# A change to a kernel

A Trainium2 kernel in raw Bass. Each change is traced through the code before it is run; then its result is given, and at the end why.

## The inputs

From the reference program:

~~~python
kernel_name = 'mk_macaron_d1_jaxref_r8_2dbc9f'
~~~

The reference program's inputs, by name, type and shape:

~~~text
L0_attn_q: float32 [2, 512, 512]
L0_attn_w_qkv: float32 [6144, 512]
L0_attn_w_dense: float32 [512, 4096]
L0_ffn_gate_w: float32 [16, 512]
L0_ffn_w_gate_up: float32 [16, 256, 512]
L0_ffn_w_down: float32 [16, 512, 128]
L0_ffn_shared_w_gate_up: float32 [1024, 512]
L0_ffn_shared_w_down: float32 [512, 512]
~~~

## The kernel

This version passes the check below. Parts that the changes do not touch are left out, as marked.

~~~python
from contextlib import ExitStack
from collections import namedtuple
import concourse.bass as bass
from concourse import mybir
F32 = mybir.dt.float32
F32R = mybir.dt.float32r
U32 = mybir.dt.uint32
I32 = mybir.dt.int32
ALU = mybir.AluOpType
ACT = mybir.ActivationFunctionType
AX_X = mybir.AxisListType.X
P = 128
BATCH, SEQ, HID = 2, 512, 512
TOK = BATCH * SEQ
TT = TOK // P
HC = HID // P
# ... lines 17 to 27 left out
DOWN_AT = {s: DOWN_ORDER.index(s) for s in DOWN_ORDER}
# ... lines 29 to 32 left out
FW = GU + HID
KV, G, D = 8, 4, 128
ST = SEQ // P
SCORE_SCALE = float(D) ** -0.5
MASKED = -1.0e30
EPS = 1e-5
TRI = [P * i * (i + 1) // 2 for i in range(ST + 1)]
COL = [0, 512, 896, 1152]
PARTS = ((0, 0), (0, 1), (1, 0))
PRODUCTS = ("a11", "s2", "s3", "a22", "a12", "s1", "s4")
WEIGHT = {"a11": "b11", "s2": "t2", "s3": "t3", "a22": "t4", "a12": "b21", "s1": "t1", "s4": "b22"}
# ... lines 44 to 55 stand in the diff
        def sb(name, shape, dt, stack=keep):
            return stack.enter_context(nc.sbuf_tensor(name, shape, dt))
        def pair(name, shape, stack=keep):
            return [sb(f"{name}_hi", shape, F32R, stack), sb(f"{name}_lo", shape, F32R, stack)]
        def sem(name):
            return keep.enter_context(nc.semaphore(name))
        def sems(prefix, names):
            return namedtuple("Sems", names)(*[sem(f"{prefix}_{n}") for n in names.split()])
        bank = [keep.enter_context(nc.psum_tensor(f"bank{i}", [P, 512], F32)) for i in range(8)]
        x = sb("x", [P, TT, HID], F32)
        xnT = pair("xnT", [P, HC, TOK])
# ... lines 67 to 72 left out
        idle = sb("idle", [P, ST], F32)
# ... lines 74 to 80 left out
        earlier = sb("earlier", [P, NEXP, NEXP], F32)
# ... lines 82 to 86 left out
        with ExitStack() as st:
            experts = sb("experts", [P, NEXP * FW], F32, st)
            xn = sb("xn", [P, TT, HID], F32, st)
            wgu = pair("wgu", [P, HC, 2, INTER], st)
            wdn = pair("wdn", [P, HID], st)
            with ExitStack() as sub:
                raw_w = [sb(f"raw_w{p}", [P, FW], F32, sub) for p in (1, 0)][::-1]
                sg = [sb(f"sg{p}", [P, 512], F32, sub) for p in range(2)]
                ab = [pair(f"ab{p}", [P, 512], sub) for p in range(2)]
# ... lines 96 to 113 left out
            with ExitStack() as sub:
                xT = [pair("xT0", [P, HC, P], sub)]
                tfront = pair("tfront", [P, FRONT], sub)
                sb("held", [P, 4 * HID], F32, sub)
                tback = [None, pair("tback1", [P, GU - FRONT], sub)]
                xT.append(pair("xT1", [P, HC, P], sub))
                tback[0] = pair("tback0", [P, GU - FRONT], sub)
                hT = sb("hT", [P, P], F32, sub)
                ht = sb("ht", [P, INTER], F32, sub)
            with ExitStack() as sub:
                sb("late_pad", [P, 2 * FW + 6 * 512], F32, sub)
                wdn_late = pair("wdn_late", [P, HID], sub)
        with ExitStack() as st:
            raw_q = sb("raw_q", [P, G, HC, D], F32, st)
            raw_kv = sb("raw_kv", [P, 2, HC, D], F32, st)
            raw_d = sb("raw_d", [P, G, HID], F32, st)
            with ExitStack() as sub:
                yg = sb("yg", [P, TT, 2, HID], F32, sub)
            left1 = {i: pair(f"left1_{i}", [P, 2 * P], st) for i in PRODUCTS}
            first_o = sb("first_o", [P, SEQ], F32, st)
            pT = pair("pT", [P, COL[ST - 1]], st)
            o_diff = sb("o_diff", [P, 2 * P], F32, st)
            sp_ = [sb(f"scores{p}", [P, TRI[ST]], F32, st) for p in range(2)]
            wqs = [pair(f"wqs{r}", [P, HC, D], st) for r in range(G)]
            wks = pair("wks", [P, HC, D], st)
            wvs = pair("wvs", [P, HC, D], st)
            right = {i: pair(f"right_{i}", [P, 2, HID // 2], st) for i in ("b11", "t2", "t3", "t1")}
            kT = [pair("kT0", [P, SEQ], st), None]
            qT = pair("qT", [P, SEQ], st)
            kT[1] = pair("kT1", [P, SEQ], st)
            left0 = [{}, {}]
            def left_block(i, parities):
                block = pair(f"left0_{i}_{len(parities)}{parities[0]}", [P, 2 * P], st)
                for b in parities:
                    left0[b][i] = block
            for i in ("a22", "s3"):
                left_block(i, (0, 1))
            for i in ("a12", "s1", "s4"):
                left_block(i, (0,))
            for i in ("a11", "s2"):
# ... lines 154 to 160 stand in the diff
            v_last = [sb(f"v_last{b}", [P, D], F32, st) for b in range(2)]
            pT_last = sb("pT_last", [P, P], F32, st)
            nmax = [sb(f"nmax{p}", [P, ST], F32, st) for p in range(2)]
            psumr = [sb(f"psumr{p}", [P, ST], F32, st) for p in range(2)]
            pinv = [sb(f"pinv{p}", [P, ST], F32, st) for p in range(2)]
            for i in ("t4", "b21", "b22"):
                right[i] = pair(f"right_{i}", [P, 2, HID // 2], st)
# ... lines 168 to 174 stand in the diff
        consts = sems("consts", "mem ident below earlier counts fold ranks zero causal0 causal")
        NORMS = 3
        norm = [sems(f"norm{n}", "var root mul transposed hi lo") for n in range(NORMS)]
        norm_chain = sem("norm_chain")
# ... lines 179 to 182 left out
        ffn = [sems(f"ffn{n}", "gu_hi gu_lo dn_hi dn_lo g_mm u_mm silu mul act_hi act_lo d_mm added")
               for n in range(2)]
        moe = [sems(f"moe{n}", "weights x_mm x_out gu_mm silu mul h_mm h_out y_mm y_out added")
# ... lines 186 to 190 left out
        att = sems("att", "w_hi w_lo proj_mm proj_hi proj_out s_mm masked exp inv normed t_mm t_hi t_lo "
                          "pv_mm o_mm added v_first left_hi left_lo left_sum right_hi right_lo right_sum")
        stored = sem("stored")
        def wait(eng, s, value):
            if isinstance(value, int) and value <= 0:
                return
            eng.wait_ge(s, value)
        ones_f = experts[:, (NEXP - 1) * FW + HID:(NEXP - 1) * FW + HID + P]
        below_f = experts[:, (NEXP - 1) * FW + HID + P:(NEXP - 1) * FW + HID + 2 * P]
        block = keep.enter_context(nc.Block())
        def ab_of(s):
            return ab[0 if s == SLOTS - 1 else s % 2]
        def down_weights(e):
            return wdn_late if e == NSH - 1 else wdn
# ... lines 205 to 211 stand in the diff
            word = eng.value_load(tile_w[0:1, bass.ds(it, 1)], min_val=0, max_val=NEXP ** (RING + 2) - 1)
            at = [(word >> 4 * k & NEXP - 1) * FW for k in range(RING + 2)]
            if not loads:
                return at, None
# ... lines 216 to 221 left out
        def exists(s, first, last):
            return first <= s <= last if isinstance(s, int) else True
        def att_slots(eng, slot):
            for k in range(8):
                slot(0, k)
            with eng.Fori(1, KV - 1) as g:
                for k in range(8):
                    slot(g, k)
            for k in range(8 + 1):
                slot(KV - 1, k)
        def att_tail(slot, first, last):
            for k in range(8 + first, 8 + last + 1):
                slot(KV - 1, k)
        UNITS = KV * BATCH * G
        def products(g, k):
            u = 8 * g + k
            if isinstance(u, int) and u > UNITS:
                done = NP * (2 * KV - 1)
                if u == UNITS + 1:
                    return [(i, done + LAST.index(i), bank[LAST_BANK[i]]) for i in LAST]
                return []
            if not exists(u, 5, UNITS):
                return []
            first = 2 * ((k - 5) % 4)
            done = 2 * NP * (g + k // 8) + DONE[k % 8]
            return [(i, done + n, bank[0 if isinstance(u, int) and u >= UNITS - 1 and i in ("s1", "s4") else 2])
                    for n, i in enumerate(PRODUCTS[first:first + 2])]
        def quad_of(g, k):
            return 2 * g + (k - 5) // 4
        def left(i, head_pair, b):
            return left1[i] if head_pair else left0[b][i]
        def last_read(i, g, k, head_pair):
            quad = 2 * g + (k - 1) // 4
            b = (k - 1) // 4 % 2
            back = 1 if head_pair or left0[0][i] is left0[1][i] else 2
            return NP * (quad - back) + PRODUCTS.index(i) + 1
        def evacuated(g, k):
            quad, r = 2 * g + k // 4, k % 4
            if r == 0:
                return att.left_lo, 2 * NP * (quad - 1) + NP + 1
            if r == 1:
                return att.left_sum, 2 * len(SUMS) * quad
            if r == 2:
                return att.left_lo, 2 * NP * quad + 1
            return att.left_sum, 2 * len(SUMS) * quad + len(SUMS)
        PROJ_AHEAD = 4
        QPOS = (0, 1, 3, 5)
        def qpos(u, r, among=QPOS):
            return r if isinstance(u, int) and u >= UNITS - G else among[r]
        XPOS = (None, 2, 4, 6)
        def first_cuts(cut, first=0, last=2 + G):
            flat = "p c d -> p (c d)"
            for n, (w, raw) in enumerate([(wks, raw_kv[:, 0]), (wvs, raw_kv[:, 1])]
# ... lines 275 to 289 left out
        def _(sp):
# ... lines 291 to 309 left out
            def feed_forward(n):
# ... lines 311 to 321 left out
                if n == 1:
                    sp.wait_ge(att.o_mm, 2 * KV * NP)
# ... lines 324 to 376 left out
            with sp.Fori(1, KV) as g:
# ... lines 378 to 381 left out
                wait(sp, att.right_hi, NP * g)
                wait(sp, att.right_lo, NP * g)
                sp.dma_start(raw_d[:], wd[bass.ds(g, 1)].rearrange("a p r h -> (a p) r h")).then_inc(loaded.d, 16)
            feed_forward(1)
            for t in range(TT):
                sp.wait_ge(ffn[1].added, HALF * BEFORE + t + 1)
# ... lines 388 to 390 left out
        def _(pool):
            nc.gpsimd.memset(experts[:, (NEXP - 1) * FW:(NEXP - 1) * FW + HID], 0.0).then_inc(consts.zero, 1)
# ... lines 393 to 410 left out
            def low_gu(n, e):
                pool.wait_ge(ffn[n].gu_hi, e + 1)
                nc.gpsimd.tensor_tensor(wgu[1][:].rearrange("p c k i -> p (c k i)"), raw_w[e % 2][:, 0:GU],
                                        wgu[0][:].bitcast(F32).rearrange("p c k i -> p (c k i)"),
                                        ALU.subtract).then_inc(ffn[n].gu_lo, 1)
            def low_dn(n, e):
                pool.wait_ge(ffn[n].dn_hi, e + 1)
                nc.gpsimd.tensor_tensor(wdn[1][:], raw_w[e % 2][:, GU:FW], wdn[0][:].bitcast(F32),
                                        ALU.subtract).then_inc(ffn[n].dn_lo, 1)
            def routed(n):
                base = n * TILES
                def back(par, at, count):
                    pool.wait_ge(tile_part.back_hi, base + count)
                    nc.gpsimd.tensor_tensor(tback[par][1][:], experts[:, bass.ds(at + FRONT, GU - FRONT)],
                                            tback[par][0][:].bitcast(F32),
                                            ALU.subtract).then_inc(tile_part.back_lo, 1)
# ... lines 427 to 438 left out
            def feed_forward(n):
# ... lines 440 to 453 left out
                for t in range(TT):
# ... lines 455 to 459 left out
                    if n == 0 and t == HALF + 1:
                        pool.wait_ge(moe[n].added, 2 * HALF)
# ... lines 462 to 475 left out
            def rights(g, k):
                def low(i):
                    n = RIGHT.index(i)
                    pool.wait_ge(att.right_hi, NP * g + n + 1)
                    if i in ("t1", "t2", "t3", "t4"):
                        pool.wait_ge(att.right_sum, 4 * g + ("t1", "t3", "t2", "t4").index(i) + 1)
                    nc.gpsimd.tensor_tensor(right[i][1][:], raw_b[i], right[i][0][:].bitcast(F32),
                                            ALU.subtract).then_inc(att.right_lo, 1)
                def combined(i, a, b):
                    nc.gpsimd.tensor_tensor(raw_b[i], raw_b[a], raw_b[b], ALU.subtract).then_inc(att.right_sum, 1)
                if k == 2:
# ... lines 487 to 503 stand in the diff
                nc.gpsimd.tensor_tensor(lo, raw, hi.bitcast(F32), ALU.subtract).then_inc(att.w_lo, 1)
            feed_forward(0)
            pool.wait_ge(ffn[0].act_lo, SLOTS)
            first_cuts(low_part, G)
# ... lines 508 to 514 left out
        def _(act):
# ... lines 516 to 609 left out
            def attention():
                def high_parts(g, k):
                    u = 8 * g + k
                    if k == 3 and exists(u, 0, UNITS - 9):
                        act.wait_ge(loaded.kv, 16 * (g + 2))
                        act.wait_ge(att.proj_mm, PROJ_AHEAD + 7 * (2 * g) + XPOS[2] + 1)
# ... lines 616 to 622 stand in the diff
                    if i == "b11":
                        act.wait_ge(loaded.d, 16 * (g + 1))
                    if i in ("t1", "t2", "t3", "t4"):
                        act.wait_ge(att.right_sum, 4 * g + ("t1", "t3", "t2", "t4").index(i) + 1)
                    used = {w: n for n, w in enumerate(WEIGHT[p] for p in PRODUCTS)}[i]
                    wait(act, att.o_mm, NP * (2 * g - 1) + used + 1)
                    nc.scalar.activation(right[i][0][:], raw_b[i], ACT.Copy).then_inc(att.right_hi, 1)
                def left_hi(g, k, i, src):
                    head_pair, b = ((k - 1) // 2) % 2, (k - 1) // 4 % 2
                    quad = 2 * g + (k - 1) // 4
                    if i in SUMS:
                        act.wait_ge(att.left_sum, len(SUMS) * (2 * quad + head_pair) + SUMS.index(i) + 1)
                    wait(act, att.o_mm, last_read(i, g, k, head_pair))
                    nc.scalar.activation(left(i, head_pair, b)[0][:], src, ACT.Copy).then_inc(att.left_hi, 1)
                def heads(g, k):
                    u = 8 * g + k
                    act.wait_ge(att.pv_mm, u)
                    if k % 2:
                        wait(act, att.left_lo, NP * (4 * g + k // 2))
                        nc.scalar.activation(first_o[:], bank[1][:], ACT.Copy)
                        left_hi(g, k, "a11", bank[1][:, 0:2 * P])
# ... lines 644 to 652 stand in the diff
                        wait(act, att.pv_mm, u)
                    if n == 2:
                        nc.scalar.activation(pT_last[:], bank[b][:, hi_col - lo_col:hi_col - lo_col + P], ACT.Copy)
                    nc.scalar.activation(pT[0][:, lo_col:hi_col], bank[b][:, 0:hi_col - lo_col],
                                         ACT.Copy).then_inc(att.t_hi, 1)
                def query(src):
                    nc.scalar.activation(q_first[:], src[:, 0:P], ACT.Copy)
                    nc.scalar.activation(qT[0][:, P:], src[:, P:], ACT.Copy).then_inc(att.proj_hi, 1)
# ... lines 661 to 663 left out
                def value(b):
                    nc.scalar.activation(v_last[b][:], bank[0][:, 3 * P:], ACT.Copy)
                    nc.scalar.activation(vv[b][0][:, 0:3, :].rearrange("p c d -> p (c d)"), bank[0][:, 0:3 * P],
                                         ACT.Copy).then_inc(att.proj_hi, 1)
                def slot(g, k):
                    u, par, r, b = 8 * g + k, k % 2, k % 4, (k // 4) % 2
                    quad = 2 * g + k // 4
# ... lines 671 to 673 left out
                    if isinstance(u, int) and u == 0:
                        act.wait_ge(att.s_mm, 3)
                        query(bank[2])
                    if exists(u, 0, UNITS - 1):
                        for n, i in enumerate((3, 2, 0, 1)):
# ... lines 679 to 682 left out
                    if r in (1, 3) and exists(u, 3, UNITS + 1):
                        left_hi(g, k - 1, "s4", first_o[:, 0:2 * P])
                    if exists(u, 1, UNITS):
                        turned_hi(u - 1, 2, COL[2], COL[3], 6)
                    if isinstance(u, int) and u == 0:
                        act.wait_ge(att.proj_mm, PROJ_AHEAD + 2)
                        key(1)
                    elif exists(u, 0, UNITS - 2):
                        turns = XPOS[1] if isinstance(u, int) and u == 1 else qpos(u, r)
                        act.wait_ge(att.proj_mm, PROJ_AHEAD + 7 * quad + turns + 1)
                        query(bank[0])
                    if isinstance(u, int) and u == UNITS:
# ... lines 695 to 697 left out
                    if r in (1, 3) and exists(u, 2, UNITS - 5):
                        act.wait_ge(att.proj_mm, PROJ_AHEAD + 7 * quad + XPOS[r] + 1)
# ... lines 700 to 718 left out
            def feed_forward(n):
                if n == 0:
                    roots(2 * n, 0)
                if n == 1:
                    turned_norm(2 * n, 0)
                    act.wait_ge(att.o_mm, NP * (2 * KV - 1) + 1)
# ... lines 725 to 760 left out
        def _(dve):
            def statistics(n, h):
# ... lines 763 to 769 left out
                if n == 1:
                    dve.wait_ge(ffn[0].added, HALF * (BEFORE + 1 + h))
                if n == 2:
                    dve.wait_ge(att.added, NP * (2 * KV - 1 + h))
# ... lines 774 to 799 left out
            def turned_norm(n, h):
                s = norm[n]
                for t in range(HALF * h, HALF * h + HALF):
                    dve.wait_ge(s.hi, t + 1)
                    nc.vector.tensor_tensor(xnT[1][:, :, t * P:(t + 1) * P],
                                            bank[norm_bank(n, t)][:].rearrange("p (c t) -> p c t", c=HC),
                                            xnT[0][:, :, t * P:(t + 1) * P].bitcast(F32),
                                            ALU.subtract).then_inc(s.lo, 1)
            def router(n):
# ... lines 809 to 829 left out
                nc.vector.tensor_tensor(below_top[:], top8[:, :, 1], top8[:, :, 0], ALU.subtract).then_inc(s.sub, 1)
# ... lines 831 to 865 left out
            def low_gu(n, e):
                dve.wait_ge(ffn[n].gu_hi, e + 1)
                nc.vector.tensor_tensor(wgu[1][:].rearrange("p c k i -> p (c k i)"), raw_w[e % 2][:, 0:GU],
                                        wgu[0][:].bitcast(F32).rearrange("p c k i -> p (c k i)"),
                                        ALU.subtract).then_inc(ffn[n].gu_lo, 1)
            def low_dn(n, e):
                dve.wait_ge(ffn[n].dn_hi, e + 1)
                w = down_weights(e)
                nc.vector.tensor_tensor(w[1][:], raw_w[e % 2][:, GU:FW], w[0][:].bitcast(F32),
                                        ALU.subtract).then_inc(ffn[n].dn_lo, 1)
            def add_down(n, s):
                f = ffn[n]
                for t in range(HALF):
                    tile = HALF * (s % 2) + t
                    dve.wait_ge(f.d_mm, HALF * DOWN_AT[s] + t + 1)
                    if s < BEFORE:
                        wait(dve, f.added, HALF * (s - 2) + t + 1)
                    else:
                        dve.wait_ge(moe[n].added, 8 * (s % 2) + 4 * (t // 2) + 3 + t % 2)
                    nc.vector.scalar_tensor_tensor(out=x[:, tile, :], in0=bank[4 + t][:], scalar=0.5,
                                                   in1=x[:, tile, :], op0=ALU.mult, op1=ALU.add).then_inc(f.added, 1)
# ... lines 887 to 891 left out
            def low(n, s):
                f = ffn[n]
                dve.wait_ge(f.act_hi, s + 1)
                nc.vector.tensor_tensor(ab_of(s)[1][:], sg[s % 2][:], ab_of(s)[0][:].bitcast(F32),
                                        ALU.subtract).then_inc(f.act_lo, 1)
# ... lines 897 to 908 left out
            def routed(n):
                m = moe[n]
                base = n * TILES
                def turned(par, count):
                    dve.wait_ge(m.x_out, count)
                    nc.vector.tensor_tensor(xT[par][1][:].rearrange("p c t -> p (c t)"), bank[2 + par][:],
                                            xT[par][0][:].bitcast(F32).rearrange("p c t -> p (c t)"),
                                            ALU.subtract).then_inc(tile_part.x_lo, 1)
                def front(at, count):
                    dve.wait_ge(tile_part.front_hi, base + count)
                    nc.vector.tensor_tensor(tfront[1][:], experts[:, bass.ds(at, FRONT)],
                                            tfront[0][:].bitcast(F32), ALU.subtract).then_inc(tile_part.front_lo, 1)
# ... lines 921 to 944 left out
            def combine(n, t):
                for m in range(2):
                    for tile in (t, t + 1):
                        if m == 0:
                            dve.wait_ge(gathered[tile], 2 * 16 * (n + 1))
                            dve.wait_ge(ffn[n].added, HALF * BEFORE)
                        wait(dve, moe[n].added, 2 * t + 2 * m - 1 + tile - t)
                        nc.vector.scalar_tensor_tensor(out=x[:, tile, :], in0=yg[:, tile, m, :],
                                                       scalar=wtop[:, tile, m:m + 1], in1=x[:, tile, :],
                                                       op0=ALU.mult, op1=ALU.add).then_inc(moe[n].added, 1)
            def attention():
                def turned_lo(u, n, lo_col, hi_col, b):
                    dve.wait_ge(att.t_hi, 3 * u + n + 1)
                    nc.vector.tensor_tensor(pT[1][:, lo_col:hi_col], bank[b][:, 0:hi_col - lo_col],
                                            pT[0][:, lo_col:hi_col].bitcast(F32), ALU.subtract).then_inc(att.t_lo, 1)
                def low(dst, src, hi, s):
                    nc.vector.tensor_tensor(dst, src, hi.bitcast(F32), ALU.subtract).then_inc(s, 1)
                def add_product(product, b):
                    i, before, o_bank = product
                    half, c = BLOCK[i]
                    part = x[:, 4 * b + 2 * half:4 * b + 2 * half + 2, c * (HID // 2):(c + 1) * (HID // 2)]
                    dve.wait_ge(att.o_mm, before + 1)
                    if isinstance(before, int) and before >= NP * (2 * KV - 1):
                        for p in [p for p in LAST[:LAST.index(i)] if BLOCK[p] == BLOCK[i]][-1:]:
                            dve.wait_ge(att.added, NP * (2 * KV - 1) + LAST.index(p) + 1)
                    nc.vector.tensor_tensor(part, o_bank[:].rearrange("p (t c) -> p t c", t=2), part,
                                            ALU.add).then_inc(att.added, 1)
                def left_lo(g, k, i, src):
                    head_pair, b = ((k - 1) // 2) % 2, (k - 1) // 4 % 2
                    quad = 2 * g + (k - 1) // 4
                    dve.wait_ge(att.left_hi, NP * (2 * quad + head_pair) + LEFT.index(i) + 1)
                    if i in SUMS:
                        dve.wait_ge(att.left_sum, len(SUMS) * (2 * quad + head_pair) + SUMS.index(i) + 1)
                    block = left(i, head_pair, b)
                    nc.vector.tensor_tensor(block[1][:], src, block[0][:].bitcast(F32),
                                            ALU.subtract).then_inc(att.left_lo, 1)
                def left_sum(dst, a, z, op):
                    nc.vector.tensor_tensor(dst, a, z, op).then_inc(att.left_sum, 1)
                def heads(g, k):
                    u = 8 * g + k
                    dve.wait_ge(att.pv_mm, u)
                    if k % 2:
                        left_lo(g, k, "a11", bank[1][:, 0:2 * P])
                        return
                    first, second = first_o[:, 0:2 * P], first_o[:, 2 * P:]
                    done = len(SUMS) * (4 * g + k // 2 - 1)
                    dve.wait_ge(att.left_hi, NP * (4 * g + k // 2 - 1) + 1)
                    left_sum(o_diff[:], first, second, ALU.subtract)
                    dve.wait_ge(att.left_hi, NP * (4 * g + k // 2 - 1) + LEFT.index("a22") + 1)
                    left_sum(second, bank[1][:, 2 * P:], second, ALU.add)
                    left_lo(g, k, "a12", bank[1][:, 0:2 * P])
                    dve.wait_ge(att.left_sum, done + 2)
                    left_sum(first, second, first, ALU.subtract)
                    left_lo(g, k, "a22", bank[1][:, 2 * P:])
                norm_then = None
                def slot(g, k):
                    nonlocal norm_then
                    u, par, r, b = 8 * g + k, k % 2, k % 4, (k // 4) % 2
                    quad = 2 * g + k // 4
                    if exists(u, 0, UNITS - 1):
                        for n, (i, bk, c) in enumerate(((3, 3, 0), (2, 4, 0), (0, 4, 384), (1, 5, 0))):
                            if n != 2:
                                dve.wait_ge(att.s_mm, 3 * u + (0, 1, 1, 2)[n] + 1)
                                nc.vector.memset(idle[:, n:n + 1], 0.0)
                            w = P * (i + 1)
                            nc.vector.tensor_tensor_reduce(sp_[par][:, TRI[i]:TRI[i + 1]], bank[bk][:, c:c + w],
# ... lines 1011 to 1031 stand in the diff
                    if isinstance(u, int) and u > UNITS:
                        todo = todo[1:]
                        left_lo(g, k - 1, "s4", first_o[:, 0:2 * P])
                        add_product(todo.pop(0), b=1)
                        scaled(2, 0, norm_then)
                        for _ in range(3):
                            add_product(todo.pop(0), b=1)
# ... lines 1039 to 1044 left out
                    if isinstance(u, int) and u == 0:
                        dve.wait_ge(att.proj_hi, 4)
                        low(qT[1][:, P:], bank[2][:, P:], qT[0][:, P:], att.proj_out)
                        dve.wait_ge(att.proj_hi, 5)
                        low(kT[1][1][:], bank[0][:], kT[1][0][:], att.proj_out)
                    elif exists(u, 0, UNITS - 2):
                        turns = 2 if isinstance(u, int) and u == 1 else qpos(u, r, (0, 1, 3, 4))
                        dve.wait_ge(att.proj_hi, 3 + 6 * quad + turns + 1)
                        low(qT[1][:, P:], bank[0][:, P:], qT[0][:, P:], att.proj_out)
                    if late and exists(u, 0, UNITS):
                        left_lo(g, k - 1, "s4", first_o[:, 0:2 * P])
                    for product in todo:
                        add_product(product, b=(k - 5) // 4 % 2)
                    if exists(u, 1, UNITS):
                        heads(g, k)
                    if exists(u, 2, UNITS - 5):
                        if r == 1:
                            dve.wait_ge(att.proj_hi, 3 + 6 * quad + 2 + 1)
                            low(kT[1 - b][1][:], bank[0][:], kT[1 - b][0][:], att.proj_out)
                        if r == 2:
                            dve.wait_ge(att.proj_mm, PROJ_AHEAD + 7 * quad + XPOS[2] + 1)
                            nc.vector.tensor_copy(vT[:], bank[0][:]).then_inc(att.proj_out, 1)
                        if r == 3:
                            dve.wait_ge(att.proj_hi, 3 + 6 * quad + 5 + 1)
                            low(vv[1 - b][1][:, 0:3, :].rearrange("p c d -> p (c d)"), bank[0][:, 0:3 * P],
                                vv[1 - b][0][:, 0:3, :].rearrange("p c d -> p (c d)"), att.proj_out)
                dve.wait_ge(consts.causal, 1)
                dve.wait_ge(att.proj_hi, 1)
                low(kT[0][1][:], bank[0][:], kT[0][0][:], att.proj_out)
                then = statistics(1, 1)
                dve.wait_ge(att.proj_hi, 2)
                low(qT[1][:, P:], bank[1][:, P:], qT[0][:, P:], att.proj_out)
                scaled(1, 1, then)
                dve.wait_ge(att.proj_hi, 3)
                nc.vector.tensor_tensor(vv[0][1][:, 0:3, :].rearrange("p c d -> p (c d)"), bank[0][:, 0:3 * P],
                                        vv[0][0][:, 0:3, :].bitcast(F32).rearrange("p c d -> p (c d)"),
                                        ALU.subtract).then_inc(att.proj_out, 2)
# ... lines 1082 to 1084 left out
            def feed_forward(n):
# ... lines 1086 to 1090 left out
                if n == 0:
                    dve.wait_ge(once.gate_hi, 1)
                    nc.vector.tensor_tensor(gw[:, :, 1, :], gw_raw[:], gw[:, :, 0, :].bitcast(F32),
                                            ALU.subtract).then_inc(once.gate_lo, 1)
# ... lines 1095 to 1118 left out
            low(0, SLOTS - 1)
# ... lines 1120 to 1126 left out
            low(1, SLOTS - 1)
# ... lines 1128 to 1131 left out
        def _(pe):
# ... lines 1133 to 1143 left out
            def router(n):
# ... lines 1145 to 1147 left out
                for b in range(BATCH):
                    pe.wait_ge(norm[2 * n].lo, HALF * (b + 1))
                    for c in range(HC):
                        nc.tensor.matmul(bank[1 + 2 * b][0:2 * NEXP, :], gw[:, c].rearrange("p a e -> p (a e)"),
                                         xnT[0][:, c, b * SEQ:(b + 1) * SEQ],
                                         start=(c == 0), stop=False, skip_group_check=True)
                        last = nc.tensor.matmul(bank[1 + 2 * b][0:NEXP, :], gw[:, c, 0, :],
                                                xnT[1][:, c, b * SEQ:(b + 1) * SEQ],
                                                start=False, stop=(c == HC - 1), skip_group_check=True)
# ... lines 1157 to 1164 left out
            def first_gate_up(n):
                f = ffn[n]
                for m, (a, b) in enumerate(PARTS):
                    if m == 0:
                        pe.wait_ge(f.gu_hi, 1)
                        pe.wait_ge(norm[2 * n].hi, HALF)
                    elif m == 1:
                        pe.wait_ge(norm[2 * n].lo, HALF)
                    else:
                        pe.wait_ge(f.gu_lo, 1)
                    for half, done in ((0, f.g_mm), (1, f.u_mm)):
                        if n == 1 and m == 0:
                            if half == 0:
                                pe.wait_ge(att.added, NP * (2 * KV - 1) + LAST.index("a12") + 1)
                            else:
                                pe.wait_ge(att.added, NP * (2 * KV - 1) + LAST.index("s4") + 1)
                        for c in range(HC):
                            last = nc.tensor.matmul(bank[2 * half][:], wgu[a][:, c, half, :], xnT[b][:, c, 0:SEQ],
                                                    start=(m == 0 and c == 0), stop=(m == 2 and c == HC - 1))
                        if m == 2:
                            last.then_inc(done, 1)
            def gate_up(n, s, halves=(0, 1)):
                f, tb, par = ffn[n], s % 2, s % 2
# ... lines 1188 to 1190 left out
                for half in halves:
                    if half == 1 and s == 2:
                        pe.wait_ge(route[n].rows, 1)
                    m = 0
                    for c in range(HC):
                        if half == 1 and s == 1 and c == 1:
                            rank(n)
                        for a, b in PARTS:
                            last = nc.tensor.matmul(bank[2 * half + par][:], wgu[a][:, c, half, :],
# ... lines 1200 to 1202 left out
                    last.then_inc((f.g_mm, f.u_mm)[half], 1)
            def down(n, s, tiles=range(HALF)):
# ... lines 1205 to 1209 left out
                for t in tiles:
                    if not second:
                        wait(pe, f.added, HALF * (s - 1) + t + 1)
                    if s == 0 and t == 3:
                        pe.wait_ge(route[n].chosen, 1)
                    for m, (a, b) in enumerate(PARTS):
                        last = nc.tensor.matmul(bank[4 + t][:], ab_of(s)[a][:, t * P:(t + 1) * P],
                                                w[b][:], start=(m == 0 and not second), stop=(m == 2 and not first),
                                                skip_group_check=True)
                    last.then_inc(f.d_mm, 1)
            def rank(n):
# ... lines 1221 to 1225 left out
                nc.tensor.matmul(bank[2][:, 0:TT * NEXP], below[:], flat, start=True, stop=False,
                                 skip_group_check=True)
                for t in range(TT):
                    last = nc.tensor.matmul(bank[2][:, (t + 1) * NEXP:(TT + 1) * NEXP], ones[:],
                                            chosen[:, t, :].unsqueeze(1).to_broadcast([P, TT - t, NEXP]),
                                            start=False, stop=(t == TT - 1), skip_group_check=True)
# ... lines 1232 to 1239 left out
            def routed(n):
                m = moe[n]
                base = n * TILES
                def turn_hidden(j, par):
                    pe.wait_ge(m.mul, j)
                    if isinstance(j, int) and j <= 2:
                        pe.wait_ge(ffn[n].added, HALF * (BEFORE - 1) + j)
                    wait(pe, m.h_out, j - 1)
                    nc.tensor.transpose(bank[4 + 1 - par][:, 0:P], ht[:], ident[:]).then_inc(m.h_mm, 1)
                def step(it, k):
# ... lines 1250 to 1255 left out
                    if isinstance(j, int) and j == TILES:
                        turn_hidden(j, par)
                    if exists(j, 0, TILES - 1):
# ... lines 1259 to 1262 left out
                        for c in range(HC):
# ... lines 1264 to 1269 left out
                            for a, b in PARTS:
# ... lines 1271 to 1275 left out
                    if exists(j, 1, TILES):
                        pe.wait_ge(m.h_out, j)
                        if isinstance(j, int) and j <= 2:
                            pe.wait_ge(ffn[n].added, HALF * (BEFORE - 1) + 2 + j)
                        wait(pe, m.y_out, j - 2)
                        last = nc.tensor.matmul(bank[6 + 1 - par][:], hT[:], experts[:, bass.ds(at[k] + GU, HID)],
# ... lines 1282 to 1285 left out
            def attention():
                def project(w, b, before, into=bank[0]):
                    wait(pe, att.proj_out, before)
                    m = 0
                    for c in range(HC):
                        for a, z in PARTS:
# ... lines 1292 to 1295 left out
                def turn_value(before):
                    wait(pe, att.proj_out, before)
                    for j in range(ST):
                        last = nc.tensor.transpose(bank[0][:, j * P:(j + 1) * P], vT[:, j * P:(j + 1) * P], ident[:])
                    last.then_inc(att.proj_mm, 1)
                def turn(par, j, b, at):
                    for i in range(j, ST):
# ... lines 1303 to 1330 stand in the diff
                    before = PROJ_AHEAD + 7 * quad
                    if exists(u, 0, UNITS - 1):
                        if isinstance(u, int) and u == 0:
                            pe.wait_ge(att.v_first, 1)
                            pe.wait_ge(att.proj_out, 2)
                        elif isinstance(u, int) and u == 2:
# ... lines 1337 to 1339 left out
                        for n, (bk, tiles) in enumerate(((3, ((3, 0),)), (4, ((2, 0), (0, 384))), (5, ((1, 0),)))):
                            wait(pe, att.masked, 4 * (u - 1) + (1, 3, 4)[n])
                            if isinstance(u, int) and u == 0:
                                wait(pe, norm[1].lo, (0, HALF + 1, HALF + 2)[n])
                            for i, c in tiles:
# ... lines 1345 to 1348 left out
                                for m, (a, z) in enumerate(PARTS):
                                    last = nc.tensor.matmul(bank[bk][:, c:c + P * (i + 1)], qT[a][:, i * P:(i + 1) * P],
                                                            kT[b][z][:, 0:P * (i + 1)], start=(m == 0), stop=(m == 2))
                            last.then_inc(att.s_mm, 1)
# ... lines 1353 to 1365 stand in the diff
                        pe.wait_ge(norm[1].lo, TT)
                        project(wks, 1, PROJ_AHEAD)
                    elif exists(u, 0, UNITS - 2):
                        if k == 7:
# ... lines 1370 to 1372 left out
                        turns = XPOS[1] if isinstance(u, int) and u == 1 else qpos(u, r)
                        project(wqs[(k + 1) % 4], ((k + 1) // 4) % 2, before + turns)
                    if isinstance(u, int) and u == UNITS - 1:
                        dense(todo.pop(0), g, k)
                    if isinstance(u, int) and u > UNITS:
# ... lines 1378 to 1384 stand in the diff
                        turn(1 - par, 2, 6, 0)
                        turn(1 - par, 3, 6, 256).then_inc(att.t_mm, 1)
                    for product in todo:
                        dense(product, g, k)
                    if exists(u, 1, UNITS):
# ... lines 1390 to 1392 left out
                        for j in range(ST):
                            if j != 3:
                                pe.wait_ge(att.t_lo, 3 * (u - 1) + j + 1)
                            if j == ST - 1:
                                last = nc.tensor.matmul(bank[1][:, j * P:SEQ], v_last[bu][:], pT_last[:],
                                                        start=False, stop=True, skip_group_check=True)
                                continue
                            for m, (a, z) in enumerate(PARTS):
                                last = nc.tensor.matmul(bank[1][:, j * P:SEQ], vv[bu][a][:, j, :],
                                                        pT[z][:, COL[j]:COL[j] + SEQ - j * P],
                                                        start=(j == 0 and m == 0), stop=False,
                                                        skip_group_check=True)
# ... lines 1405 to 1479 left out
    return dict(x=q.reshape(TOK, HID), ffn_w=ffn_w, gate_w=gate_w, wq=wq, wkv=wkv, wd=wd)
# ... lines 1481 to 1496 left out
~~~

## The check

Each version is built for the chip and then run in the instruction-level simulator with its race detector on. The run must end, and the outputs must be finite and agree with the reference within bounds. A version can fail by a data race, a semaphore race, a deadlock, NaN or inf, wrong values, a read of memory that it has not written, or a refusal by the build. The simulator fills memory that was never written with NaN and refuses most reads of bytes that still belong to an earlier tile.

## Change 1, to the kernel above

~~~diff
--- before.py
+++ after.py
@@ -44,12 +44,12 @@
 BLOCK = {"a11": (0, 0), "s2": (0, 1), "s3": (1, 1), "a22": (1, 0), "a12": (0, 0), "s1": (1, 1), "s4": (0, 1)}
 FRESH = ("a11", "a12", "s1")
 NP = len(PRODUCTS)
-LEFT = ("a11", "a12", "a22", "s3", "s1", "s2", "s4")
-RIGHT = ("b11", "t3", "t1", "t2", "t4", "b21", "b22")
+LEFT = ("a11", "a12", "a22", "s2", "s1", "s3", "s4")
+RIGHT = ("b11", "t2", "t3", "t1", "t4", "b21", "b22")
 SUMS = ("s3", "s1", "s2", "s4")
 DONE = (-8, -7, -5, -3, -1, 0, 2, 4)
 LAST = ("a11", "a12", "s2", "s1", "s3", "s4", "a22")
-LAST_BANK = {"a11": 3, "s2": 3, "s3": 3, "a22": 3, "a12": 0, "s1": 2, "s4": 2}
+LAST_BANK = {"a11": 3, "s2": 3, "s3": 3, "a22": 3, "a12": 2, "s1": 5, "s4": 5}
 def build(nc, x_in, ffn_w, gate_w, wq, wkv, wd, out):
     keep = ExitStack()
     with keep:
@@ -154,7 +154,8 @@
                 left_block(i, (0, 1))
             left_block("a12", (1,))
             vT = sb("vT", [P, SEQ], F32, st)
-            vv = [pair(f"vv{b}", [P, ST, D], st) for b in range(2)]
+            vv = [pair(f"vv{b}", [P, ST - 1, D], st) for b in range(2)]
+            right_sum = sb("right_sum", [P, 2, HID // 2], F32, st)
             causal = sb("causal", [P, 512], F32, st)
             q_first = sb("q_first", [P, P], F32, st)
             k_first = [sb(f"k_first{b}", [P, P], F32, st) for b in range(2)]
@@ -168,7 +169,7 @@
             for i in ("s1", "s4"):
                 left_block(i, (1,))
             raw_b = {f"b{j + 1}{c + 1}": raw_d[:, j::2, c * (HID // 2):(c + 1) * (HID // 2)] for j in range(2) for c in range(2)}
-            raw_b |= dict(t1=raw_b["b11"], t3=raw_b["b12"], t2=raw_b["b11"], t4=raw_b["b11"])
+            raw_b |= dict(t1=raw_b["b11"], t3=raw_b["b12"], t2=right_sum[:], t4=right_sum[:])
         x_rows = nc.dram_tensor("x_rows", [TILES * P, HID], F32).ap()
         y_rows = nc.dram_tensor("y_rows", [TILES * P, HID], F32).ap()
         loaded = sems("loaded", "x0 x1 x2 x3 gate q kv d")
@@ -205,7 +206,7 @@
         def norm_bank(n, t):
             if n == 1:
                 return t
-            return 4 + t % 4
+            return 0 if (n, t) == (2, 1) else 4 + t % 4
         def copies(n, k, count):
             return 16 * (n * len(range(k, TILES, RING)) + count)
         def places(eng, it, loads=False):
@@ -487,17 +488,18 @@
                     low("b11")
                     combined("t1", "b12", "b11")
                     combined("t3", "b22", "b12")
+                    pool.wait_ge(att.right_sum, 4 * g + 1)
+                    combined("t2", "b22", "t1")
                 if k == 3:
+                    low("t2")
                     low("t3")
                 if k == 4:
+                    combined("t4", "b21", "t2")
                     low("t1")
-                    combined("t2", "b22", "t1")
-                    low("t2")
                 if k == 5:
-                    combined("t4", "b21", "t2")
                     low("t4")
+                    low("b21")
                 if k == 6:
-                    low("b21")
                     low("b22")
             def low_part(hi, lo, raw, count):
                 wait(pool, att.w_hi, count)
@@ -616,7 +618,7 @@
                     if 4 <= k <= 7 and exists(u, 0, UNITS - 9):
                         act.wait_ge(loaded.q, 16 * (g + 2))
                         act.wait_ge(att.proj_mm, PROJ_AHEAD + 7 * (2 * g + (k - 1) // 4) + QPOS[(k - 1) % 4] + 1)
-                    for i in {2: ("b11",), 3: ("t3",), 4: ("t1", "t2"), 5: ("t4",), 6: ("b21", "b22")}.get(k, ()):
+                    for i in {2: ("b11",), 3: ("t2", "t3"), 4: ("t1",), 5: ("t4", "b21"), 6: ("b22",)}.get(k, ()):
                         right_hi(g, i)
                     cuts(g, k, high_part)
                 def right_hi(g, i):
@@ -644,9 +646,9 @@
                     else:
                         left_hi(g, k, "a12", bank[1][:, 0:2 * P])
                         left_hi(g, k, "a22", bank[1][:, 2 * P:])
+                        left_hi(g, k, "s2", first_o[:, 0:2 * P])
+                        left_hi(g, k, "s1", first_o[:, 2 * P:])
                         left_hi(g, k, "s3", o_diff[:])
-                        left_hi(g, k, "s1", first_o[:, 2 * P:])
-                        left_hi(g, k, "s2", first_o[:, 0:2 * P])
                 def turned_hi(u, n, lo_col, hi_col, b):
                     act.wait_ge(att.t_mm, 3 * u + n + 1)
                     if n == 0:
@@ -1011,21 +1013,22 @@
                                                            causal[:, 512 - w:512], -SCORE_SCALE, 3.0e38, ALU.add,
                                                            ALU.min, nmax[par][:, i:i + 1]).then_inc(att.masked, 1)
                     late = r in (1, 3) and exists(u, 3, UNITS + 1)
+                    todo = products(g, k)
                     if isinstance(u, int) and u == UNITS:
-                        add_product(products(g, k)[-1], b=0)
+                        add_product(todo[-1], b=0)
                         norm_then = statistics(2, 0)
-                    if late:
-                        for i, src in (("s3", o_diff[:]), ("s1", first_o[:, 2 * P:]), ("s2", first_o[:, 0:2 * P])):
-                            left_lo(g, k - 1, i, src)
-                        left_sum(first_o[:, 0:2 * P], bank[1][:, 0:2 * P], first_o[:, 0:2 * P], ALU.subtract)
+                        todo = products(g, k + 1)
                     if exists(u, 1, UNITS):
                         turned_lo(u - 1, 0, COL[0], COL[1], 6)
                         turned_lo(u - 1, 1, COL[1], COL[2], 7)
-                    todo = products(g, k)
-                    if isinstance(u, int) and u == UNITS:
-                        todo = products(g, k + 1)
+                    if late:
+                        left_lo(g, k - 1, "s2", first_o[:, 0:2 * P])
                     if r and todo and exists(u, 0, UNITS):
                         add_product(todo.pop(0), b=(k - 5) // 4 % 2)
+                    if late:
+                        left_lo(g, k - 1, "s1", first_o[:, 2 * P:])
+                        left_lo(g, k - 1, "s3", o_diff[:])
+                        left_sum(first_o[:, 0:2 * P], bank[1][:, 0:2 * P], first_o[:, 0:2 * P], ALU.subtract)
                     if isinstance(u, int) and u == UNITS:
                         add_product(todo[0], b=1)
                         todo = []
@@ -1303,28 +1306,29 @@
                         last = nc.tensor.transpose(bank[b][:, at + (i - j) * P:at + (i - j + 1) * P],
                                                    sp_[par][:, TRI[i] + j * P:TRI[i] + (j + 1) * P], ident[:])
                     return last
-                def dense(product, g, k):
+                def dense(product, g, k, head_pairs=(0, 1)):
                     i, before, o_bank = product
                     quad, b = quad_of(g, k), (k - 5) // 4 % 2
                     n = RIGHT.index(WEIGHT[i])
                     pe.wait_ge(att.right_lo, NP * (quad // 2 if isinstance(quad, int) else g - (k < 5)) + n + 1)
-                    pe.wait_ge(att.left_lo, 2 * NP * quad + NP + LEFT.index(i) + 1)
+                    pe.wait_ge(att.left_lo, 2 * NP * quad + NP * head_pairs[-1] + LEFT.index(i) + 1)
                     fresh = i in FRESH
                     if isinstance(before, int) and before > NP * (2 * KV - 1):
                         chain = [p for p in LAST if LAST_BANK[p] == LAST_BANK[i] and LAST.index(p) < LAST.index(i)]
                         pe.wait_ge(att.added, NP * (2 * KV - 1) + (LAST.index(chain[-1]) + 1 if chain else 0))
                     elif not isinstance(before, int) or o_bank is bank[2] or i == "s4":
                         wait(pe, att.added, before)
-                    for half in range(2):
-                        m = 0
-                        for head_pair in range(2):
-                            for a, z in PARTS:
+                    for head_pair in head_pairs:
+                        for half in range(2):
+                            for m, (a, z) in enumerate(PARTS):
                                 last = nc.tensor.matmul(o_bank[:, half * 2 * P:(half + 1) * 2 * P],
                                                         left(i, head_pair, b)[a][:, half * P:(half + 1) * P],
-                                                        right[WEIGHT[i]][z][:, head_pair], start=(fresh and half + m == 0),
-                                                        stop=(half == 1 and m == 5), skip_group_check=True)
-                                m += 1
-                    last.then_inc(att.o_mm, 1)
+                                                        right[WEIGHT[i]][z][:, head_pair],
+                                                        start=(fresh and head_pair + half + m == 0),
+                                                        stop=(head_pair == 1 and half == 1 and m == 2),
+                                                        skip_group_check=True)
+                    if head_pairs[-1] == 1:
+                        last.then_inc(att.o_mm, 1)
                 def slot(g, k):
                     u, par, r, b = 8 * g + k, k % 2, k % 4, (k // 4) % 2
                     quad = 2 * g + k // 4
@@ -1353,13 +1357,16 @@
                     todo = products(g, k)
                     if isinstance(u, int) and u == UNITS:
                         dense(todo.pop(), g, k)
+                        last_products = products(g, k + 1)
+                        dense(last_products[LAST.index("a12")], g, k + 1, (0,))
+                        dense(last_products[LAST.index("s1")], g, k + 1, (0,))
                     if exists(u, 1, UNITS):
                         pe.wait_ge(att.normed, 4 * u)
                         wait(pe, att.t_lo, 3 * (u - 1))
                         turn(1 - par, 0, 6, 0).then_inc(att.t_mm, 1)
                         turn(1 - par, 1, 7, 0).then_inc(att.t_mm, 1)
                     if isinstance(u, int) and u == UNITS:
-                        dense(products(g, k + 1)[0], g, k + 1)
+                        dense(last_products[LAST.index("a11")], g, k + 1)
                     if r and todo and exists(u, 0, UNITS):
                         dense(todo.pop(0), g, k)
                     if isinstance(u, int) and u == 0:
@@ -1378,7 +1385,7 @@
                         for product in todo[1:]:
                             if product[0] == "s3":
                                 turn_norm(2, 0)
-                            dense(product, g, k)
+                            dense(product, g, k, (1,) if product[0] in ("a12", "s1") else (0, 1))
                         todo = []
                     if exists(u, 1, UNITS):
                         pe.wait_ge(att.t_lo, 3 * (u - 1) + 1)
~~~

### Trace

1. The diff, in order.
- `LEFT`, `RIGHT`: the orders of left and right operands; s2 and t2 move earlier. `LAST_BANK`: a12 goes from bank 0 to 2, s1 and s4 from 2 to 5.
- `vv` loses its fourth chunk; `right_sum` [P,2,256] F32 is new.
- `raw_b`: t2 and t4 now live in `right_sum`.
- `norm_bank`: (2,1) moves from bank 5 to bank 0.
- Pool `rights`, activation `right_hi` and `heads`: reordered.
- Vector `slot`: s2, s1, s3 and the s4 sum move behind `turned_lo`; s2 goes before the first add.
- Tensor `dense`: `head_pairs`, head pair as outer loop, one increment only with pair 1. At u=64 the pair-0 parts of a12 and s1 are issued early; at u=65 only pair 1.

2. Space. `vv` was 4 tensors of 2048 B and is 4 of 1536 B, a saving of 2048 B; `right_sum` costs 2*256*4 = 2048 B. `causal` and everything later keep their addresses. The fourth chunk had no use in the printed lines: writers take `[:, 0:3]`, and for j=3 the product reads `v_last` and `pT_last`. The space is neutral.

3. Does `right_sum` lose t2 too early? Pool order at k=2: b11 low, t1, t3, wait `4 * g + 1`, then t2 = b22 - t1. At k=3 `low("t2")` waits `right_hi` 7g+2 (t2 has index 1) and `right_sum` 4g+3. So the activation read of t2 is over before k=4 runs `combined("t4", "b21", "t2")` in place. t4 is read by both engines at k=5; the next t2 is written at the next g, after `low("t4")` waited `right_hi` 7g+5. t1 stays in b11, which nothing overwrites now. The DMA into `raw_d` waits 7g on both counters. The buffer holds.

4. Do the counters match their indices? Activation writes b11 | t2, t3 | t1 | t4, b21 | b22, and Pool the same: equal to `RIGHT`. For left, activation writes a11, a12, a22, s2, s1, s3, s4; vector writes a11, a12, a22, then s2, s1, s3, s4: equal to `LEFT`. `right_sum` and `left_sum` keep their orders. Activation's s2 waits the third left sum, which vector issues inside `heads` after waiting only for a12's predecessor a11 and for a22, both earlier on activation. No cycle.

5. Could the moved vector work deadlock at k=5? Vector does `turned_lo`, s2 low, then waits the a11 product. The tensor queue's a11 needs `left_lo` 14*quad+8, from the odd slot before. Its s2 needs 14*quad+11, done before that vector wait. The value product waits `left_sum` through `evacuated`, at most the s4 sum, which needs only a11's `o_mm`, earlier in the tensor queue. It runs through. s4's sum writes `first_o[:, 0:2P]` after s2 low waited `left_hi`, so activation's read of s2 is done.

6. u=64, g=7, k=8. `products` gives s4 with before=104 in bank 0. Then a12 with (0,), before=106: chain empty in bank 2, wait `added` >= 105. Then s1, before=108, bank 5, chain empty, same wait. Vector's first act at u=64 is the s4 add, giving 105, and it needs only the s4 product just issued. The vector queue is a strict FIFO by the Trainium skill's PSUM page, so 105 also follows the last score read of bank 5 for u=63. `left_lo` for a12 is 14*15+2=212 (from u=62), for s1 214+1=215 (from u=63). Both are met.

7. The accumulation flags. The start matmul is pair 0, half 0, m=0; it clears the whole bank's bits and half 1 then overwrites, pair 1 adds. Between the two parts of a12 (bank 2) and s1 (bank 5), the tensor queue writes banks 6, 7, 3 and 1, and no printed line touches 2 or 5. At u=65 a12, s1 run with (1,) and increment once, so `o_mm` still follows `LAST`. s4 waits s1's add, 109. Values hold.

8. Bank 0 for (2,1). Is the first write free? `turn_norm(2, 0)` runs before s3 at u=65; bank 0 last held s4 of quad 14, whose add is `added` 105, already awaited by the tensor queue. Free.

9. Who reads that transpose, and who overwrites it? Vector's `turned_norm` reads `bank[norm_bank(n, t)]`, so bank 0 for t=1, and raises `s.lo`. The next tensor writer of bank 0 is `first_gate_up(1)`: half 0 writes `bank[2 * half]` = bank 0 in m=0. Its waits before that are `f.gu_hi` 1, `norm[2 * n].hi` >= 4 and `att.added` >= 105+1+1 = 107. `norm.lo` >= 4 comes only with m=1, after m=0 has put four matmuls into bank 0, the first of them with start.

10. Does any of the three imply lo for t=1? `hi` is activation's read of the bank; vector waits for hi before its own read, so hi >= 4 says nothing of lo. `added` 107 is a12's add, which vector issues before `scaled(2, 0, norm_then)`, hence before the transposed norm exists. `gu_hi` is the shared expert's high part; the printed activation lines give `turned_norm(2 * n, 0)` and then a wait on `o_mm`, none on lo. The tensor queue's own earlier waits are the last products': a22 waits s3's add, 110. In the printed vector lines s3's add stands after `scaled`, and s4's and a22's adds follow in the loop over `todo`; neither 107 nor 110 is after the low norm parts.

11. Was this closed before by the bank? Yes: with t=1 in bank 5, gate (0) and up (2) met no norm bank. The old half-0 wait on a12 guarded a12's bank 0, now bank 2; bank 0's new reader has no such wait. The interior of `turn_norm` and the call order in the tensor `feed_forward` are left out. A router call first would wait for all of lo, but then the m=0 and m=1 waits in `first_gate_up` would be idle, so that order is not indicated.

12. What would collide. Vector's low read of bank 0 (all 128 partitions) against tensor matmuls into the same bank. The PSUM page says two engines in one bank and quadrant need a semaphore; overwritten early, xnT's low part for tile 1 would also be wrong. Up's bank 2 is guarded by 111, which follows a12's add.

13. Weighing: sums, orders, space and split accumulation all close. The one open access is `first_gate_up(1)` m=0 in bank 0 against vector's low part of norm tile 1, which printed waits do not order. Left-out waits could close it. The forecast is a data race on PSUM bank 0.

Verdict before the run: it fails with a data race (chance of passing: 36 in 100).

### Result

The version failed with a data race.

~~~text
PsumBankConflict: PSUM bank conflict (core 0): PE WRITE(bank0) and the earlier DVE READ(bank0) both use PSUM bank 0, partitions 0-31, and nothing orders them: the earlier instruction is DVE instruction #1873 and engine PE is only synchronized with DVE instructions through #1871.
Prior Instruction I-7535 : DVE TensorTensor wait:S[norm2_hi]>=2 out=[dt.float32r@xnT_lo_set+128:[[4096, 128], [1024, 4], [1, 128]]] in=[dt.float32@bank0_set:[[512, 128], [1, 512]], dt.float32@xnT_hi_set+128:[[4096, 128], [1024, 4], [1, 128]]] op=AluOpType.subtract  update:S[norm2_lo]++1
Current Instruction I-12778 :  PE Matmult wait:S[att_added]>=107 out=[dt.float32@bank0_set:[[512, 128], [1, 512]]] in=[dt.float32r@xnT_hi_set:[[4096, 128], [1, 512]], dt.float32r@wgu_hi_set:[[1024, 128], [1, 128]]] start_tensor_calc=True stop_tensor_calc=False tile_size=(128, 128) tile_position=(0, 0) 
~~~

## Trying a fix

Steps 9 and 10 found this fault: PE's I-12778, which waits `att_added` >= 107, is the first gate matmul into bank 0. DVE's I-7535 (#1873), tile 1's low part behind `norm2_hi` >= 2, lies beyond #1871. That half needs `norm[2].lo` >= 2; a12 has left bank 0.

~~~diff
--- before.py
+++ after.py
@@ -1179,5 +1179,5 @@
                         if n == 1 and m == 0:
                             if half == 0:
-                                pe.wait_ge(att.added, NP * (2 * KV - 1) + LAST.index("a12") + 1)
+                                pe.wait_ge(norm[2 * n].lo, 2)
                             else:
                                 pe.wait_ge(att.added, NP * (2 * KV - 1) + LAST.index("s4") + 1)
~~~

The second low increment belongs to #1873 itself, so PE writes bank 0 after that read. It needs `norm2_hi` >= 2, and PE already waits for 4, so a cycle is unlikely. Dropping 107 loses nothing: a22's `dense` awaits 110, and bank 2 keeps 111. The main risk is a hidden conflict on bank 5 in left-out lines, where s1 and s4 now meet later norm tiles or down products. Chance of passing: 85 in 100.

The patched version passed the check.

The run bears out the pair and the cure; the patched version was not run on a chip. The wait counts the reader's own increment, so the fault is cured and the moved tile stays in bank 0. Given up is the overlap of the first gate matmuls with the low parts of tiles 0 and 1. In the printed lines bank 2 now needs only a12's add; up's wait for 111 also covers s4's add, which now reads bank 5.

## Why change 1 failed

Within one PSUM bank and quadrant a new writer must be ordered after every reader on another engine, and a wait on one reader stands for another only where that other is ordered before it. Before the change tile 1 sat in bank 5, which gate and up do not touch. A chip could be harmed (not run): the Trainium skill's PSUM page says such accesses at the same time raise an error and colliding reads mostly return wrong data, and an early write would spoil the low part.

The trace in hindsight. The forecast was right, and by the true cause: steps 9 and 10.

Step 4 is false in "waiting only for a12's predecessor a11 and for a22": `heads` also waits for `att.pv_mm`, for a12's `left_hi` inside `left_lo`, and for `done + 2`. Step 5 is false in "needs only a11's `o_mm`": before the s4 sum the vector queue also runs the s1 and s3 lows, which wait for `left_hi`. Step 7 is too wide in "no printed line touches 2 or 5": s1's first part writes bank 5 between a12's two parts, and a12's second part writes bank 2 between s1's two parts. In the printed lines each product's own bank is left alone in between, so the sums hold. None of the three changes the outcome.

Recounted as correct: 212, 215, 105, 107, 109, 110, 111, and 2048 B each way.

Steps 9 to 11 rested on left-out lines for the call order and other waits; the result settles that none there orders the pair. The patched version passed, so the bank 5 conflict that its forecast feared did not show.

To carry over. When a change moves a PSUM tile to another bank, list the next writers of that bank and check that each is ordered, by its own wait or through other waits, after every reader of the tile on another engine: here the vector low part (`lo`), not only the ScalarE high part (`hi`).
